# A change to a kernel

A Trainium2 kernel in raw Bass. Each change is traced through the code before it is run; then its result is given, and at the end why.

## The inputs

From the reference program:

~~~python
kernel_name = 'mk_gnn_resnorm_d4_gnn_r8_8fa63c'
~~~

The reference program's inputs, by name, type and shape:

~~~text
x: float32 [6250, 128]
src: int32 [106250]
dst: int32 [106250]
edge_attr_128: float32 [106250, 128]
edge_attr_16: float32 [106250, 16]
edge_attr_64: float32 [106250, 64]
L0_gnn_eps: float32 [4]
L0_gnn_W1: float32 [4, 128, 128]
L0_gnn_b1: float32 [4, 128]
L0_gnn_bn1_g: float32 [4, 128]
L0_gnn_bn1_b: float32 [4, 128]
L0_gnn_W2: float32 [4, 128, 128]
L0_gnn_b2: float32 [4, 128]
L0_gnn_bn2_g: float32 [4, 128]
L0_gnn_bn2_b: float32 [4, 128]
L0_gnn_obn_g: float32 [4, 128]
L0_gnn_obn_b: float32 [4, 128]
L0_gnn_ln_g: float32 [128]
L0_gnn_ln_b: float32 [128]
L0_gnn_fp_W1: float32 [128, 256]
L0_gnn_fp_b1: float32 [256]
L0_gnn_fp_ln1_g: float32 [256]
L0_gnn_fp_ln1_b: float32 [256]
L0_gnn_fp_W2: float32 [256, 128]
L0_gnn_fp_b2: float32 [128]
L0_gnn_fp_ln2_g: float32 [128]
L0_gnn_fp_ln2_b: float32 [128]
L1_gnn_W_S_w: float32 [128, 128]
L1_gnn_W_S_b: float32 [128]
L1_gnn_W_T_w: float32 [128, 128]
L1_gnn_W_T_b: float32 [128]
L1_gnn_T_w: float32 [128, 64]
L1_gnn_T_b: float32 [128]
L2_gnn_We: float32 [16, 128]
L2_gnn_be: float32 [128]
L2_gnn_W1: float32 [4, 128, 128]
L2_gnn_b1: float32 [4, 128]
L2_gnn_W2: float32 [4, 128, 128]
L2_gnn_b2: float32 [4, 128]
L2_gnn_gamma: float32 [4, 128]
L2_gnn_beta: float32 [4, 128]
L3_gnn_WQ: float32 [128, 128]
L3_gnn_WK: float32 [128, 128]
L3_gnn_WV: float32 [128, 128]
L3_gnn_WE: float32 [128, 128]
L3_gnn_bn_gamma: float32 [128]
L3_gnn_bn_beta: float32 [128]
~~~

## The kernel

This version passes the check below. Parts that the changes do not touch are left out, as marked.

~~~python
from contextlib import ExitStack
import numpy as np
import concourse.bass as bass
from concourse import mybir
F32, I32 = mybir.dt.float32, mybir.dt.int32
ALU, ACT = mybir.AluOpType, mybir.ActivationFunctionType
ds = bass.ds
N, E, D = 6250, 106250, 128
P = 128
LAYERS = 4
HEADS = 8
DH = D // HEADS
# ... lines 13 to 15 left out
TILES = -(-N // P)
BUCKETS = TILES + 1
NODES_PAD = BUCKETS * P
PER = 4
RING = 4
COLS = -(-E // (P * PER * RING)) * PER * RING
E_PAD = COLS * P
CHUNKS = (E + TILES * (P - 1)) // P + -(-(E_PAD - E) // P)
CHUNKS = -(-CHUNKS // (PER * RING)) * PER * RING
SLOTS = CHUNKS * P
LEAD = 3
LOOK = PER * RING
TCOLS = -(-CHUNKS // P)
GROUPS = CHUNKS // PER
TRIPS = GROUPS // RING
LOADS = COLS // PER // RING
TAIL = CHUNKS - COLS + PER
NT = 125
NTILES = N // NT
BLK = 2 * NT
NBLK = N // BLK
SLOTS_PS = 5
# ... lines 38 to 43 stand in the diff
    at, where = 0, {}
    for name, width in (("w1", LAYERS * D), ("w2", LAYERS * D), ("v1", LAYERS * D), ("v2", LAYERS * D),
                        ("f1", 2 * D), ("f2", 2 * D), ("ws", D), ("wt", D), ("we", D), ("kv", 2 * D), ("q", D)):
        where[name] = at
        at += width
    return where, at
def row_columns():
    at, where = 0, {}
    for name, width in (("ln_g", D), ("ln_b", D), ("f_b1", 2 * D), ("f_g1", 2 * D), ("f_h1", 2 * D),
                        ("f_b2", D), ("f_g2", D), ("f_h2", D), ("v_b2", LAYERS * D), ("gamma", LAYERS * D),
                        ("beta", LAYERS * D), ("eps", LAYERS)):
# ... lines 55 to 57 left out
def feature_columns():
    names = [f"{n}{l}" for n in ("b1", "bn1_g", "bn1_b", "b2", "bn2_g", "bn2_b", "obn_g", "obn_b", "v_b1")
             for l in range(LAYERS)] + ["s_b", "bn_g", "bn_b"]
    return {n: i for i, n in enumerate(names)}, len(names)
W_AT, W_N = weight_columns()
R_AT, R_N = row_columns()
# ... lines 64 to 107 left out
def rolled(eng, count, body):
    body(0, True)
    if count > 1:
        with eng.Fori(1, count) as i:
            body(i, False)
class Chain:
    def __init__(self, eng, sem):
        self.eng, self.sem, self.n, self.base, self.k = eng, sem, 0, None, 0
# ... lines 116 to 121 left out
    def wait(self):
        self.eng.wait_ge(self.sem, self.n if self.base is None else self.base + self.k)
    def link(self, ins):
        self.mark(ins)
        self.wait()
    def trip(self, i, per):
        self.base, self.k = self.n + i * per, 0
    def leave(self, trips, per):
        assert self.k == per, (self.k, per)
        self.n, self.base = self.n + trips * per, None
def program(nc, A):
    ctx = ExitStack()
    with ctx:
        def sb(name, shape, dt=F32):
            return ctx.enter_context(nc.sbuf_tensor(name, shape, dt))
        def sem(name):
            return ctx.enter_context(nc.semaphore(name))
        rec_d = nc.dram_tensor("rec_d", [SLOTS, REC_D], F32).ap()
        rec_s = nc.dram_tensor("rec_s", [SLOTS, REC_S], F32).ap()
        tile_row = {w: nc.dram_tensor(f"tile_row_{w}", [TCOLS, P], I32).ap() for w in "ds"}
        table = {"x": A["x"], "out": A["out"],
                 "xg": nc.dram_tensor("x_table", [N, D], F32).ap(),
                 "kv": nc.dram_tensor("kv_table", [N, 2 * D], F32).ap()}
        big = sb("big", [P, 5 * NODES_PAD])
        weights = sb("weights", [P, W_N])
        rows = sb("rows", [P, R_N])
        feats = sb("feats", [P, C_N])
        attr_w = sb("attr_w", [A64 + 2, D])
        ea_w = sb("ea_w", [A16 + 1, D])
        idx = {w: sb(f"idx_{w}", [P, CHUNKS + LOOK], I32) for w in "ds"}
        node = {w: sb(f"node_{w}", [P, CHUNKS + LOOK]) for w in "ds"}
        tile_at = sb("tile_at", [1, TCOLS * P], I32)
        packed = {w: sb(f"packed_{w}", [1, LEAD + TCOLS * P // PER], I32) for w in "ds"}
        last_chunk = {w: sb(f"last_chunk_{w}", [1, BUCKETS], I32) for w in "ds"}
        gath = sb("gath", [P, RING, PER, D])
        onehot = sb("onehot", [P, RING, PER, P])
        idx_ring = sb("idx_ring", [P, RING, PER], I32)
        q_ring = sb("q_ring", [P, RING, PER], I32)
# ... lines 160 to 165 stand in the diff
        mv = sb("mv", [P, NTILES * 3])
        mv3 = mv[:, :].rearrange("p (t s) -> p t s", s=3)
        scale = sb("scale", [P, NTILES])
        shift = sb("shift", [P, NTILES])
        eps1 = sb("eps1", [P, LAYERS])
        small_i = sb("small_i", [P, 2, BUCKETS], I32)
        ps = ctx.enter_context(nc.psum_tensor("ps", [P, 8, 512], F32))
        before = onehot[:, 0, 0, :]
        ones = onehot[:, 0, 1, :]
        small = onehot[:, 1, :, :].rearrange("p k e -> p (k e)")[:, 0:8 * BUCKETS]\
            .rearrange("p (a b) -> p a b", b=BUCKETS)
        small_pack, small_tile = (onehot[0:1, 2, k:k + 2, :].rearrange("p k e -> p (k e)")[:, 0:TCOLS * P // PER]
# ... lines 178 to 185 left out
        def row(name, width=D):
            name, l = name if isinstance(name, tuple) else (name, 0)
            at = R_AT[name] + l * D
            return rows[0:NT, at:at + width]
# ... lines 190 to 192 left out
        def part_of_big(shape, start=None):
            if start is not None:
                at[0] = start
            n = int(np.prod(shape[1:]))
            v = big[0:shape[0], at[0]:at[0] + n]
            at[0] += n
            assert at[0] <= 5 * NODES_PAD
            if len(shape) == 4:
                v = v.rearrange("p (a b c) -> p a b c", a=shape[1], b=shape[2])
            elif len(shape) == 3:
                v = v.rearrange("p (a b) -> p a b", a=shape[1])
            return v
        meta_d = part_of_big([P, COLS, 2], HT * NODES_PAD).bitcast(I32)
        pos_d = part_of_big([P, COLS]).bitcast(I32)
        key = {w: part_of_big([P, COLS]).bitcast(I32) for w in "ds"}
# ... lines 208 to 216 stand in the diff
        attr_t = part_of_big([P, RING, PER * P])
        a16_t = gath[0:A16 + 1, :, :, :].rearrange("p r k e -> p r (k e)")
        blank = part_of_big([P, REC_D], RE * NODES_PAD)
        blank_s = part_of_big([P, REC_S])
        meta_in = {"d": part_of_big([P, CHUNKS, 2], NA * NODES_PAD).bitcast(I32),
                   "s": part_of_big([P, CHUNKS, 2], HT * NODES_PAD).bitcast(I32)}
        attr_r = part_of_big([P, RING, PER, A64 + 2], RE * NODES_PAD)
        ea_r = part_of_big([P, RING, PER, D], HT * NODES_PAD)
        msg_r = part_of_big([P, RING, PER, D])
        kv_r = part_of_big([P, RING, PER, 2 * D], NA * NODES_PAD)
        eh_r = part_of_big([P, RING, PER, D])
        spare = sb("spare", [P, COLS * 3 + RING * PER * REC_S])
        meta_s = spare[:, 0:2 * COLS].rearrange("p (c m) -> p c m", m=2).bitcast(I32)
        pos_s = spare[:, 2 * COLS:3 * COLS].bitcast(I32)
        rec2 = spare[:, 3 * COLS:].rearrange("p (r k w) -> p r k w", r=RING, k=PER)
        sc_r = spare[:, 0:RING * PER * D].rearrange("p (r h d) -> p r h d", r=RING, d=DH)
# ... lines 233 to 238 stand in the diff
        dve_chain = sem("dve_chain")
        score_chain = sem("score_chain")
        totals_ready = sem("totals_ready")
        sums_ready = sem("sums_ready")
        tiles_ready = sem("tiles_ready")
        ranked = sem("ranked")
        moved = sem("moved")
        blank_s_done = sem("blank_s_done")
        blanked = sem("blanked")
        att_in = [sem(f"att_in{q}") for q in range(RING)]
        att2_in = [sem(f"att2_in{q}") for q in range(RING)]
        rec_mm, silu_done, rec_ready = sem("rec_mm"), sem("silu_done"), sem("rec_ready")
        rec2_ready = sem("rec2_ready")
        rec_out = [sem(f"rec_out{q}") for q in range(RING)]
        rec2_out = [sem(f"rec2_out{q}") for q in range(RING)]
# ... lines 254 to 259 stand in the diff
        gathered = {k: [sem(f"gathered_{k}{q}") for q in range(RING)] for k in ("sum", "attr", "msg", "attn")}
        turned, turned_in, q_rows = sem("turned"), sem("turned_in"), sem("q_rows")
        pads_zero = sem("pads_zero")
        hidden_full, hidden_free = sem("hidden_full"), sem("hidden_free")
        added = sem("added")
        ln_fifth = sem("ln_fifth")
        edge_in = {k: [sem(f"edge_in_{k}{q}") for q in range(RING)] for k in ("attr", "msg", "attn")}
# ... lines 267 to 274 left out
        def walk(eng, **mine):
            seen = {}
            stage = [0]
            def do(kind, *args):
                names = [kind, (kind, args[0])] if kind == "edges" else [kind]
# ... lines 280 to 309 left out
            return [[((x >> (6 * k)) & (63 * P)).with_bounds(min_val=0, max_val=NODES_PAD - P)
                     for k in range(PER)] for x in v]
        def onehots_before(n):
            return n["edges"] * (GROUPS + 1)
        src_of = {"sum": "d", "attr": "s", "msg": "d", "attn": "d"}
        @block.sync
        def _(sp):
# ... lines 317 to 327 stand in the diff
                sp.wait_ge(tiles_ready, k + 1)
                with nc.allow_non_contiguous_dma(reason="a few hundred values"):
                    sp.dma_start(tile_row[w].rearrange("k p -> p k"), small_i_tiles).then_inc(moved, 16)
                sp.wait_ge(moved, 32 * k + 16)
                sp.dma_start(tile_at[:, :], tile_row[w].rearrange("k p -> (k p)").unsqueeze(0)).then_inc(moved, 16)
                sp.wait_ge(moved, 32 * k + 32)
                r, b = (rec_d, blank) if w == "d" else (rec_s, blank_s)
                tail = (rd if w == "d" else rs)[:, CHUNKS - TAIL:CHUNKS, :]
                sp.dma_start(tail, b.unsqueeze(1).to_broadcast([P, TAIL, b.shape[1]])).then_inc(blanked, 16)
                with sp.Fori(0, BUCKETS) as i:
                    c = sp.value_load(last_chunk[w][0:1, ds(i, 1)], min_val=0, max_val=SLOTS - P)
                    sp.wait_ge(blanked, 16 * (BUCKETS + 1) * k + 16 * i + 16)
                    sp.dma_start(r[ds(c, P), :], b).then_inc(blanked, 16)
# ... lines 341 to 346 stand in the diff
                def trip(i, first):
                    for q in range(RING):
                        if not first:
                            sp.wait_ge(rec_ready, RING * i + q - RING + 1)
                        cols = ds((i * RING + q) * PER * P, PER * P)
                        sp.dma_start(attr_t[:, q, :], A["attr128_t"][:, cols]).then_inc(att_in[q], 16)
                        sp.dma_start(a16_t[:, q, :], A["attr16_t"][:, cols]).then_inc(att_in[q], 16)
                rolled(sp, LOADS, trip)
                for q in range(RING):
                    sp.wait_ge(rec_out[q], 16 * PER * LOADS)
                sp.wait_ge(ranked, 2)
                sp.nop(nofuse=True).then_inc(stage_done, 1)
            def load_attr64():
                a64 = A["attr64"].rearrange("(c p) w -> p c w", p=P)
                def trip(i, first):
                    for q in range(RING):
                        if not first:
                            sp.wait_ge(rec2_out[q], 16 * PER * i)
                        sp.dma_start(rec2[:, q, :, 0:A64], a64[:, ds((i * RING + q) * PER, PER), :])\
                          .then_inc(att2_in[q], 16)
                rolled(sp, LOADS, trip)
            def load_meta(n, w):
                if w == "d":
                    src = rd[:, :, 2 * D:REC_D]
                else:
                    for q in range(RING):
                        sp.wait_ge(rec2_out[q], 16 * PER * LOADS)
                    src = rs[:, :, A64 + 2:REC_S]
                sp.dma_start(meta_in[w], src.bitcast(I32)).then_inc(meta_loaded, 16)
            def edges(n, way, tab, l):
                if way == "sum":
                    if l == 0:
                        prepare("s")
                        sp.nop(nofuse=True).then_inc(blank_s_done, 1)
# ... lines 381 to 385 left out
                with sp.Fori(0, TRIPS) as i:
                    for q in range(RING):
                        sp.wait_ge(idx_ready, base + RING * i + q + 1)
# ... lines 389 to 391 left out
            sp.wait_ge(stage_done, total)
        @block.gpsimd
        def _(pool):
# ... lines 395 to 407 left out
            def scatter_d(n):
                def trip(i, first):
                    for q in range(RING):
                        pool.wait_ge(rec_ready, RING * i + q + 1)
                        pool.nop(nofuse=True)
                        for k in range(PER):
                            pool.indirect_dma_start(
                                rec_d, bass.IndirectOffsetOnAxis(ap=idx_ring[:, q, k:k + 1], axis=0),
                                rec[:, q, k, :], None).then_inc(rec_out[q], 16)
                rolled(pool, LOADS, trip)
            def scatter_s(start, trips):
                def trip(i, first):
                    for q in range(RING):
                        g = RING * i + q
                        if not first:
                            pool.wait_ge(rec2_out[q], 16 * PER * i)
                            pool.nop(nofuse=True)
                        pool.tensor_copy(rec2[:, q, :, A64 + 2:REC_S].bitcast(I32), meta_s[:, ds(g * PER, PER), :])
                        pool.tensor_copy(q_ring[:, q, :], pos_s[:, ds(g * PER, PER)]).then_inc(pool_step, 1)
                        pool.wait_ge(pool_step, 2 + g + 1)
                        pool.wait_ge(att2_in[q], 16 * (i + 1))
                        pool.nop(nofuse=True)
                        for k in range(PER):
                            pool.indirect_dma_start(
                                rec_s, bass.IndirectOffsetOnAxis(ap=q_ring[:, q, k:k + 1], axis=0),
                                rec2[:, q, k, :], None).then_inc(rec2_out[q], 16)
# ... lines 434 to 438 left out
            def edges(n, way, tab, l):
# ... lines 440 to 455 left out
        def _(pe):
# ... lines 457 to 461 left out
            def scatter_d(n):
                def trip(i, first):
                    for q in range(RING):
                        pe.wait_ge(att_in[q], 32 * i + 32)
                        if not first or q >= 2:
                            pe.wait_ge(rec_ready, RING * i + q - 1)
                        for k in range(PER):
                            c = slice(k * P, (k + 1) * P)
                            pe.matmul(ps[:, q % 2, c], attr_t[:, q, c], weight("we"), start=True, stop=True)
                            last = pe.matmul(ps[:, 2 + q % 2, c], a16_t[:, q, c], ea_w[:, :], start=True, stop=True)
                        last.then_inc(rec_mm, 1)
# ... lines 473 to 478 left out
            def edges_attn():
                def q_of(g, q, at_, base):
                    pe.wait_ge(onehot_ready, base + g + 1)
                    for k in range(PER):
                        last = pe.transpose(ps[:, 4 + q % 2, k * P:(k + 1) * P], onehot[:, q, k, :], ident[:, :])
                    last.then_inc(turned, 1)
                    pe.wait_ge(turned_in, g + 1)
                    for k in range(PER):
                        last = pe.matmul(ps[:, 6 + q % 2, k * P:(k + 1) * P], oht_r[:, q % 2, k, :],
                                         big[:, ds(at_[k] + RE * NODES_PAD, P)], start=True, stop=True)
                    last.then_inc(q_rows, 1)
                def sums(g, q):
                    pe.wait_ge(attn_ready, g + 1)
                    for k in range(PER):
# ... lines 493 to 496 left out
                        last = pe.matmul(ps[:, at2, c + P:c + 2 * P], gath[:, q, k, :], onehot[:, q, k, :],
                                         start=True, stop=True)
                    last.then_inc(seg_done, 1)
                return q_of, sums
            def edges(n, way, tab, l):
                base, done = onehots_before(n), n["edges", way]
                if way == "attn":
                    q_of, sums = edges_attn()
                    q_of(0, 0, tiles_of(mybir.EngineType.PE, "d", 0, 1)[0], base)
                    def trip(i, first):
                        at_ = tiles_of(mybir.EngineType.PE, "d", i * RING + 1, RING)
                        for q in range(RING):
                            q_of(i * RING + q + 1, (q + 1) % RING, at_[q], base)
                            if not (first and q == 0):
                                sums(i * RING + q - 1, (q - 1) % RING)
# ... lines 512 to 514 left out
                with pe.Fori(0, TRIPS) as i:
                    for q in range(RING):
                        pe.wait_ge(onehot_ready, base + RING * i + q + 1)
                        if way in ("sum", "attr"):
                            pe.wait_ge(gathered[way][q], 16 * PER * (done * TRIPS + i + 1))
                        if way == "attr":
                            pe.wait_ge(edge_in[way][q], 16 * (done * TRIPS + i + 1))
                        if way == "msg":
                            pe.wait_ge(msg_ready, done * GROUPS + RING * i + q + 1)
                        src = msg_r if way == "msg" else gath
                        for k in range(PER):
                            c = slice(k * P, (k + 1) * P)
                            last = pe.matmul(ps[:, q, c], src[:, q, k, :], onehot[:, q, k, :], start=True, stop=True)
                            if way == "attr":
                                last = pe.matmul(ps[0:A64 + 2, RING + q, c], attr_r[:, q, k, :], onehot[:, q, k, :],
                                                 start=True, stop=True)
                        last.then_inc(seg_done, 1)
            def blocks(n, one, fixed=False, ready=None):
                base = n["blocks"] * NBLK
                def sweep(i, first):
                    for s in range(SLOTS_PS):
# ... lines 536 to 539 left out
                        one(i * SLOTS_PS + s, s).then_inc(mm_full, 1)
# ... lines 541 to 545 left out
            def linear(n, terms, func, bias, dst, g, b):
                def one(j, s):
                    for t, (w, src) in enumerate(terms):
                        k = P if w != "attr" else A64 + 2
                        lhs = attr_w[:, :] if w == "attr" else weight(w[0], w[1] * D)
                        last = pe.matmul(ps[:, s, 0:BLK], lhs, T(src, rows_=k)[:, ds(j * BLK, BLK)],
# ... lines 552 to 554 left out
            def to_nat(n, src, dst):
                def one(j, s):
                    for k in range(2):
                        last = pe.transpose(ps[0:NT, s, k * D:(k + 1) * D], T(src)[:, j * BLK + k * NT:j * BLK + (k + 1) * NT],
# ... lines 559 to 561 left out
            def to_t(n, src, w, off, dst):
                def one(j, s):
                    for k in range(2):
                        last = pe.transpose(ps[:, s, k * NT:(k + 1) * NT],
# ... lines 566 to 569 left out
            def linear_nat(n, terms, w, bias, dst):
                def one(j, s):
                    for k in range(2):
                        for t, (src, name, off) in enumerate(terms):
                            last = pe.matmul(ps[0:NT, s, k * w:(k + 1) * w], T(src)[:, j * BLK + k * NT:j * BLK + (k + 1) * NT],
# ... lines 575 to 577 left out
            def norm_linear(n, src, mid, w, bias, g, b):
                def one(j, s):
                    return pe.matmul(ps[:, s, 0:BLK], weight(w[0], w[1] * D), T(mid)[:, ds(j * BLK, BLK)],
                                     start=True, stop=True)
                blocks(n, one, ready=lambda j: pe.wait_ge(act_blk, n["applied"] * NBLK + j + 1))
            def norm_out(n, src, dst, func, tab):
                def one(j, s):
                    for k in range(2):
                        last = pe.transpose(ps[0:NT, s, k * D:(k + 1) * D],
                                            T(XT)[:, j * BLK + k * NT:j * BLK + (k + 1) * NT], ident[:, :])
                    return last
                blocks(n, one, fixed=True, ready=lambda j: pe.wait_ge(added, n["norm_out"] * NBLK + j + 1))
            def layer_norm(n, b, w, g, h, relu, to, tab, have):
# ... lines 591 to 598 left out
                def one(j, s):
                    for k in range(2):
                        at_ = b * NODES_PAD + (2 * j + k) * w
                        last = pe.transpose(ps[:, s, k * NT:(k + 1) * NT], big[0:NT, at_:at_ + D], ident[0:NT, 0:NT])
                    return last
                blocks(n, one, fixed=True, ready=ready)
            def conv(n, l):
# ... lines 606 to 610 left out
                def one(j, s):
# ... lines 612 to 614 left out
                    for k in range(2):
                        last = pe.matmul(ps[0:NT, s, k * D:(k + 1) * D],
# ... lines 617 to 621 left out
            def q_tiles(n, src, dst):
                pe.wait_ge(pads_zero, 1)
                def one(j, s):
                    for k in range(2):
                        c = (2 * j + k) * P
                        last = pe.matmul(ps[:, s, k * P:(k + 1) * P], T(src, NODES_PAD)[:, c:c + P], weight("q"),
# ... lines 628 to 634 left out
        def _(act):
            def scatter_d(n):
                def trip(i, first):
                    for q in range(RING):
                        g = RING * i + q
                        act.wait_ge(rec_mm, g + 1)
                        if not first:
                            act.wait_ge(rec_out[q], 16 * PER * i)
                        act.activation(rec[:, q, :, 0:D], ps[:, q % 2, :].rearrange("p (k f) -> p k f", f=D), ACT.Copy)
                        act.activation(rec[:, q, :, D:2 * D], ps[:, 2 + q % 2, :].rearrange("p (k f) -> p k f", f=D),
                                       ACT.Silu)
                        act.copy(rec[:, q, :, 2 * D:REC_D].bitcast(I32), meta_d[:, ds(g * PER, PER), :])
                        act.copy(idx_ring[:, q, :], pos_d[:, ds(g * PER, PER)]).then_inc(rec_ready, 1)
                rolled(act, LOADS, trip)
            def edges(n, way, tab, l):
                done = n["edges", way]
                if way == "msg":
                    with act.Fori(0, TRIPS) as i:
                        for q in range(RING):
                            act.wait_ge(msg_sum, done * GROUPS + RING * i + q + 1)
                            act.activation(msg_r[:, q, :, :], msg_r[:, q, :, :], ACT.Relu).then_inc(msg_ready, 1)
                if way == "attn":
                    def turn(g, q):
# ... lines 658 to 671 stand in the diff
            def attend(n):
                root(n, mv[:, 1:2])
            def evacuate(n, one, end):
                base = n["blocks"] * NBLK
                with act.Fori(0, SWEEPS) as i:
                    for s in range(SLOTS_PS):
                        act.wait_ge(mm_full, base + SLOTS_PS * i + s + 1)
                        one(i * SLOTS_PS + s, s).then_inc(mm_free, 1)
                if end:
                    act.wait_ge(mm_free, base + NBLK)
                    act.nop(nofuse=True).then_inc(stage_done, 1)
            def linear(n, terms, func, bias, dst, g, b):
                base = n["blocks"] * NBLK
                evacuate(n, lambda j, s: act.activation(T(dst)[:, ds(j * BLK, BLK)], ps[:, s, 0:BLK], func,
                                                        bias=feat(bias)), g is None)
                if g is not None:
                    root(n, mv[:, 1:2])
            def to_nat(n, src, dst):
                evacuate(n, lambda j, s: act.activation(
                    big[0:NT, ds(dst * NODES_PAD + j * 2 * D, 2 * D)], ps[0:NT, s, 0:2 * D], ACT.Copy), True)
            def to_t(n, src, w, off, dst):
                evacuate(n, lambda j, s: act.activation(T(dst)[:, ds(j * BLK, BLK)], ps[:, s, 0:BLK], ACT.Copy), True)
            def apply(dst, src, func, j):
                act.activation(T(dst)[:, ds(j * BLK, BLK)], T(src)[:, ds(j * BLK, BLK)], func,
                               bias=shift[:, 0:1], scale=scale[:, 0:1]).then_inc(act_blk, 1)
# ... lines 697 to 704 left out
            FIFTH = NTILES // 5
# ... lines 706 to 709 left out
            def end_of(n, tab):
                if tab is not None:
                    act.wait_ge(fifth_stored, 16 * 5 * (n["io_fifths"] + 1))
                act.nop(nofuse=True).then_inc(stage_done, 1)
# ... lines 714 to 732 left out
            def layer_norm(n, b, w, g, h, relu, to, tab, have):
# ... lines 734 to 748 left out
                def fifth(i, first):
                    for k in range(FIFTH):
                        t = big[0:NT, ds(b * NODES_PAD + k * w + i * (FIFTH * w), w)]
                        last = act.activation(t, t, ACT.Identity, bias=shift[0:NT, ds(i * FIFTH + k, 1)],
                                              scale=scale[0:NT, ds(i * FIFTH + k, 1)])
                    last.then_inc(ln_part, 1)
# ... lines 755 to 762 left out
            def conv(n, l):
                for j in range(NBLK):
                    act.wait_ge(hidden_full, n["conv"] * NBLK + j + 1)
                    act.activation(T(HT)[:, j * BLK:(j + 1) * BLK], hid(j), ACT.Silu,
                                   bias=feat(f"v_b1{l}")).then_inc(hidden_free, 1)
            def q_tiles(n, src, dst):
                evacuate(n, lambda j, s: act.activation(T(dst, NODES_PAD)[:, ds(j * 2 * P, 2 * P)],
                                                        ps[:, s, 0:2 * P], ACT.Copy), True)
            def store(n, b, tab, w):
                act.dma_start(table[tab].rearrange("(t p) w -> p t w", p=NT), nat(b, w)).then_inc(io_done, 16)
                act.wait_ge(io_done, 16 * (n["io"] + 1))
                act.nop(nofuse=True).then_inc(stage_done, 1)
            def load_x(n, b):
                act.dma_start(nat(b), A["x"].rearrange("(t p) w -> p t w", p=NT)).then_inc(io_done, 16)
                act.wait_ge(io_done, 16 * (n["io"] + 1))
                act.nop(nofuse=True).then_inc(stage_done, 1)
            walk(act, scatter_d=scatter_d, edges=edges, linear=linear, to_nat=to_nat, to_t=to_t,
                 norm_apply=norm_apply, norm_linear=norm_linear, norm_out=norm_out, layer_norm=layer_norm,
                 attend=attend, conv=conv, q_tiles=q_tiles, store=store, load_x=load_x)
        @block.vector
# ... lines 783 to 798 stand in the diff
                    last = dve.memset(node[w][:, CHUNKS:], -1.0)
                last.then_inc(stage_done, 1)
            def rank(n, w):
                k = "ds".index(w)
                meta = meta_d if w == "d" else meta_s
                ch.link(dve.tensor_single_scalar(tile_i, key[w], 7, ALU.arith_shift_right))
# ... lines 805 to 815 stand in the diff
                ch.link(dve.tensor_copy(small_i[:, 0, :], small[:, 1, :]))
                ch.link(dve.tensor_single_scalar(small_i[:, 1, :], small_i[:, 0, :], 7, ALU.arith_shift_right))
                ch.link(dve.tensor_copy(small[:, 2, :], small_i[:, 1, :]))
                ch.link(dve.tensor_tensor_scan(small[:, 3, :], ones[:, 0:BUCKETS], small[:, 2, :], 0.0,
                                               ALU.mult, ALU.add))
                ch.link(dve.tensor_tensor(small[:, 4, :], small[:, 3, :], small[:, 2, :], ALU.subtract))
                ch.link(dve.scalar_tensor_tensor(small[:, 5, :], small[:, 4, :], float(P), ps[:, 7, 0:BUCKETS],
                                                 ALU.mult, ALU.add))
                ch.link(dve.tensor_scalar(small[:, 5, :], small[:, 5, :], -1.0, None, ALU.add))
                ch.link(dve.tensor_scalar(small[:, 6, :], small[:, 3, :], -1.0, 0.0, ALU.add, ALU.max))
                dve.tensor_scalar(last_chunk[w][:, :], small[0:1, 6, :], float(P), None, ALU.mult)
                for c in range(TCOLS):
                    ch.link(dve.tensor_scalar(small[:, 7, c:c + 1], part[:, :], float(c * P), None, ALU.add))
                    ch.link(dve.tensor_scalar(small[:, 1, :], small[:, 4, :], small[:, 7, c:c + 1], 0.0, ALU.is_le,
# ... lines 830 to 845 stand in the diff
                acc = small_pack
                ch.link(dve.tensor_copy(acc, four[:, :, PER - 1]))
                for k in reversed(range(PER - 1)):
                    ch.link(dve.tensor_copy(small_tile, four[:, :, k]))
                    ch.link(dve.scalar_tensor_tensor(acc, acc, 64.0, small_tile, ALU.mult, ALU.add))
                dve.tensor_copy(packed[w][:, LEAD:], acc)
                dve.wait_ge(meta_loaded, 16 * ("ds".index(w) + 1))
                dve.tensor_copy(idx[w][:, 0:CHUNKS], meta_in[w][:, :, 0])
                dve.tensor_copy(node[w][:, 0:CHUNKS], meta_in[w][:, :, 1]).then_inc(stage_done, 1)
            def edges(n, way, tab, l):
                w, done = src_of[way], n["edges", way]
                for q in range(RING):
                    dve.tensor_copy(idx_ring[:, q, :], idx[w][:, q * PER:(q + 1) * PER]).then_inc(idx_ready, 1)
                if way == "sum":
                    dve.tensor_scalar(T(AC), T(XT), eps1[:, l:l + 1], None, ALU.mult)
# ... lines 861 to 865 left out
                ch.link(dve.memset(T(AC, NODES_PAD)[:, N:], 0.0))
# ... lines 867 to 871 left out
                def add(g, q, at_, between=()):
                    dve.wait_ge(seg_done, n["edges"] * GROUPS + g + 1)
                    if way in ("sum", "attr"):
                        free(g, q)
                    for k in range(PER):
                        c = slice(k * P, (k + 1) * P)
                        ch.wait()
# ... lines 879 to 893 left out
                def one_hots(g, q):
                    dve.tensor_tensor(onehot[:, q, :, :], iota[:, :].unsqueeze(1).to_broadcast([P, PER, P]),
                                      node[w][:, ds(g * PER, PER)].unsqueeze(2).to_broadcast([P, PER, P]),
                                      ALU.is_equal).then_inc(onehot_ready, 1)
                def message(i, q):
                    dve.wait_ge(gathered[way][q], 16 * PER * (done * TRIPS + i + 1))
                    dve.wait_ge(edge_in[way][q], 16 * (done * TRIPS + i + 1))
                    dve.tensor_tensor(msg_r[:, q, :, :], gath[:, q, :, :], ea_r[:, q, :, :], ALU.add)\
                       .then_inc(msg_sum, 1)
                def times_q(i, q):
                    dve.wait_ge(gathered[way][q], 16 * PER * (i + 1))
                    dve.wait_ge(q_rows, i * RING + q + 1)
                    sch.mark(dve.tensor_tensor(gath[:, q, :, :], kv_r[:, q, :, 0:D],
                                               ps[:, 6 + q % 2, :].rearrange("p (k f) -> p k f", f=D), ALU.mult))
                def times_eh(i, q):
                    dve.wait_ge(edge_in[way][q], 16 * (i + 1))
                    sch.wait()
                    sch.mark(dve.tensor_tensor(gath[:, q, :, :], gath[:, q, :, :], eh_r[:, q, :, :], ALU.mult))
                def head_sums(q):
                    sch.wait()
                    sch.mark(dve.tensor_reduce(heads[:, q, :], gath[:, q, :, :].rearrange("p k (h d) -> p (k h) d", d=DH),
                                               mybir.AxisListType.X, ALU.add))
                def clamp(q):
                    sch.wait()
                    dve.tensor_scalar(heads[:, q, :], heads[:, q, :], -5.0 * DH ** 0.5, 5.0 * DH ** 0.5,
                                      ALU.max, ALU.min).then_inc(score_ready, 1)
                def times_scores(g, q):
                    ch.wait()
                    dve.wait_ge(exp_done, g + 1)
                    sc = sc_r[:, q, :, :].rearrange("p (k h) d -> p k (h d)", k=PER)
                    dve.tensor_tensor(gath[:, q, :, :], kv_r[:, q, :, D:2 * D], sc, ALU.mult).then_inc(attn_ready, 1)
                def free_read(g, q):
                    if way == "attn":
                        dve.wait_ge(attn_ready, g + 1)
# ... lines 928 to 934 stand in the diff
                        sch.trip(i, 3 * RING)
                    if not first:
                        ch.k -= lag * adds
                    at_ = tiles_of(mybir.EngineType.DVE, w, i * RING - lag, RING)
# ... lines 939 to 946 stand in the diff
                            if not (first and q == 0):
                                steps.append(lambda: free_read(g - 1, before_q))
                        elif way == "msg":
                            steps = [lambda: one_hots(g + 1, (q + 1) % RING), lambda: message(i, q), lambda: None,
                                     lambda: free_read(g, q)]
                        else:
                            steps = [lambda: one_hots(g + 1, (q + 1) % RING)]
                        if first and q < lag:
                            for step in steps:
                                step()
                        else:
                            add(g - lag, (q - lag) % RING, at_[q], steps)
                rolled(dve, TRIPS, trip)
                ch.k += lag * adds
                ch.leave(TRIPS, RING * adds)
                ch.n -= lag * adds
                at_ = tiles_of(mybir.EngineType.DVE, w, GROUPS - lag, lag)
                last = lambda: None
                if way == "attn":
                    sch.leave(TRIPS, 3 * RING)
                    last = lambda: times_scores(GROUPS - 1, RING - 1)
# ... lines 968 to 971 left out
                ch.wait()
                dve.nop(nofuse=True).then_inc(stage_done, 1)
            def bn_finish(n, g, b):
                ch.link(dve.bn_aggr(mv[:, 0:2], stats[:, 0:NBLK * 6]))
                dve.tensor_scalar(mv[:, 1:2], mv[:, 1:2], EPS, None, ALU.add).then_inc(var_ready, 1)
# ... lines 977 to 981 left out
            def linear(n, terms, func, bias, dst, g, b):
# ... lines 983 to 990 left out
                ch.wait()
                bn_finish(n, g, b)
            def norm_apply(n, src, dst, func, then):
# ... lines 994 to 998 left out
                ch.wait()
                bn_finish(n, *then)
            def norm_linear(n, src, mid, w, bias, g, b):
                base = n["blocks"] * NBLK
                with dve.Fori(0, SWEEPS) as i:
                    ch.trip(i, SLOTS_PS)
                    for s in range(SLOTS_PS):
                        d = T(src)[:, ds(s * BLK + i * (SLOTS_PS * BLK), BLK)]
                        dve.wait_ge(mm_full, base + SLOTS_PS * i + s + 1)
                        dve.tensor_scalar(d, ps[:, s, 0:BLK], feat(bias), None, ALU.add).then_inc(mm_free, 1)
# ... lines 1009 to 1011 left out
                ch.wait()
                bn_finish(n, g, b)
            def norm_out(n, src, dst, func, tab):
                with dve.Fori(0, NBLK) as j:
                    dve.wait_ge(act_blk, n["applied"] * NBLK + j + 1)
                    x = T(XT)[:, ds(j * BLK, BLK)]
                    dve.tensor_tensor(x, x, T(dst)[:, ds(j * BLK, BLK)], ALU.add).then_inc(added, 1)
            def q_tiles(n, src, dst):
                dve.memset(T(src, NODES_PAD)[:, N:], 0.0).then_inc(pads_zero, 1)
            def conv(n, l):
# ... lines 1022 to 1037 left out
                ch.wait()
                dve.nop(nofuse=True).then_inc(stage_done, 1)
            def linear_nat(n, terms, w, bias, dst):
                base = n["blocks"] * NBLK
                with dve.Fori(0, SWEEPS) as i:
                    for s in range(SLOTS_PS):
# ... lines 1044 to 1048 left out
                        else:
                            ins = dve.tensor_tensor(d.rearrange("p (t w) -> p t w", w=w),
# ... lines 1051 to 1054 left out
                dve.nop(nofuse=True).then_inc(stage_done, 1)
            def layer_norm(n, b, w, g, h, relu, to, tab, have):
                if not have:
# ... lines 1058 to 1063 left out
                    ch.wait()
# ... lines 1065 to 1072 left out
                dve.tensor_scalar(sq, sq, EPS, None, ALU.add).then_inc(var_ready, 1)
# ... lines 1074 to 1078 left out
                for i in range(5):
# ... lines 1080 to 1084 left out
                    last = dve.tensor_tensor(x, x, row(h, w).unsqueeze(1).to_broadcast([NT, k, w]), ALU.add)
                    if relu:
                        ch.link(last)
                        last = dve.tensor_scalar(x, x, 0.0, None, ALU.max)
                    last.then_inc(ln_fifth, 1)
                if to is None and tab is None:
                    if g is not None:
                        dve.wait_ge(ln_fifth, 5 * n["scaled"] + 5)
                    dve.nop(nofuse=True).then_inc(stage_done, 1)
            def add_(n, a, b):
                dve.tensor_tensor(nat(a), nat(a), nat(b), ALU.add).then_inc(stage_done, 1)
            def copy(n, a, b):
                dve.tensor_copy(nat(a), nat(b)).then_inc(stage_done, 1)
            def attend(n):
# ... lines 1099 to 1107 left out
                ch.wait()
                bn_finish(n, "bn_g", "bn_b")
            walk(dve, setup=setup, rank=rank, scatter_d=scatter_d, load_meta=load_meta,
                 edges=edges, linear=linear, norm_apply=norm_apply, norm_linear=norm_linear, norm_out=norm_out,
                 linear_nat=linear_nat, layer_norm=layer_norm, add=add_, copy=copy, attend=attend, conv=conv,
                 q_tiles=q_tiles)
def kernel(**inputs):
# ... lines 1115 to 1129 left out
    src, dst = g["src"], g["dst"]
    if src.dtype != np.int32:
        src, dst = src.astype(np.int32), dst.astype(np.int32)
# ... lines 1133 to 1157 left out
    A = {k: nc.dram_tensor(f"in_{k}", v.shape, mybir.dt.from_np(v.dtype), kind="ExternalInput").ap()
         for k, v in arrays.items()}
    A["out"] = nc.dram_tensor("out", (N, D), F32, kind="ExternalOutput").ap()
# ... lines 1161 to 1163 left out
~~~

## The check

Each version is built for the chip and then run in the instruction-level simulator with its race detector on. The run must end, and the outputs must be finite and agree with the reference within bounds. A version can fail by a data race, a semaphore race, a deadlock, NaN or inf, wrong values, a read of memory that it has not written, or a refusal by the build. The simulator fills memory that was never written with NaN and refuses most reads of bytes that still belong to an earlier tile.

## Change 1, to the kernel above

~~~diff
--- before.py
+++ after.py
@@ -38,6 +38,7 @@
 SWEEPS = NBLK // SLOTS_PS
 REC_D = D + D + 2
 REC_S = A64 + 2 + 2
+STEP = 10
 PARTS = (8, 8, 8)
 XT, HT, AC, NA, RE = range(5)
 def weight_columns():
@@ -160,6 +161,7 @@
         heads = sb("heads", [P, RING, PER * HEADS])
         iota = sb("iota", [P, P])
         part = sb("part", [P, 1])
+        one = sb("one", [P, 1])
         ident = sb("ident", [P, P])
         stats = sb("stats", [P, NTILES * 6])
         st3 = stats[0:NT, :].rearrange("p (t s) -> p t s", s=6)
@@ -208,9 +210,8 @@
         val = {w: part_of_big([P, COLS]).bitcast(I32) for w in "ds"}
         tile_i = part_of_big([P, COLS]).bitcast(I32)
         tile_f = part_of_big([P, COLS])
-        equal = part_of_big([P, COLS])
-        count = part_of_big([P, COLS])
-        match = part_of_big([P, COLS])
+        equal = [part_of_big([P, COLS]) for _ in range(2)]
+        count = [part_of_big([P, COLS]) for _ in range(2)]
         pos_f = part_of_big([P, COLS])
         ones_c = part_of_big([P, COLS])
         rec = part_of_big([P, RING, PER, REC_D])
@@ -233,6 +234,7 @@
         oht_r = spare[:, RING * PER * D:RING * PER * D + 2 * PER * P].rearrange("p (r k e) -> p r k e", r=2, k=PER)
         pos = {"d": pos_d, "s": pos_s}
         stage_done = sem("stage_done")
+        keys_in = sem("keys_in")
         loaded = sem("loaded")
         consts = sem("consts")
         pool_step = sem("pool_step")
@@ -254,6 +256,7 @@
         meta_loaded = sem("meta_loaded")
         idx_ready = sem("idx_ready")
         onehot_ready = sem("onehot_ready")
+        distances = sem("distances")
         msg_sum, msg_ready = sem("msg_sum"), sem("msg_ready")
         attn_ready, score_ready, exp_done = sem("attn_ready"), sem("score_ready"), sem("exp_done")
         seg_done = sem("seg_done")
@@ -317,11 +320,13 @@
             rd = rec_d.rearrange("(c p) w -> p c w", p=P)
             rs = rec_s.rearrange("(c p) w -> p c w", p=P)
             def setup(n):
+                for w, name in (("d", "dst"), ("s", "src")):
+                    sp.dma_start(key[w], A[f"{name}_key"]).then_inc(keys_in, 16)
+                for w, name in (("d", "src"), ("s", "dst")):
+                    sp.dma_start(val[w], A[f"{name}_val"]).then_inc(keys_in, 16)
                 for dst, src in ((T(XT), A["x_t"]), (weights[:, :], A["weights"]), (feats[:, :], A["feats"]),
                                  (rows[:, :], A["rows"].partition_broadcast(P)),
-                                 (attr_w[:, :], A["attr_w"]), (ea_w[:, :], A["ea_w"]),
-                                 (key["d"], A["dst_key"]), (key["s"], A["src_key"]),
-                                 (val["d"], A["src_val"]), (val["s"], A["dst_val"])):
+                                 (attr_w[:, :], A["attr_w"]), (ea_w[:, :], A["ea_w"])):
                     sp.dma_start(dst, src).then_inc(loaded, 16)
             def prepare(w):
                 k = "ds".index(w)
@@ -341,6 +346,7 @@
                 sp.wait_ge(blanked, 16 * (BUCKETS + 1) * (k + 1))
             def rank(n, w):
                 prepare(w)
+                sp.wait_ge(loaded, 16 * 6)
                 sp.wait_ge(ranked, 1)
                 sp.nop(nofuse=True).then_inc(stage_done, 1)
             def scatter_d(n):
@@ -658,14 +664,28 @@
                         act.wait_ge(turned, g + 1)
                         act.activation(oht_r[:, q % 2, :, :], ps[:, 4 + q % 2, :].rearrange("p (k e) -> p k e", e=P),
                                        ACT.Copy).then_inc(turned_in, 1)
+                    def one_hots(g, q, wait):
+                        if wait:
+                            act.wait_ge(seg_done, n["edges"] * GROUPS + g - RING + 1)
+                        for k in range(PER):
+                            last = act.activation(onehot[:, q, k, :], iota[:, :], ACT.Abs, scale=-1.0,
+                                                  bias=node["d"][:, ds(g * PER + k, 1)])
+                        last.then_inc(distances, 1)
+                        act.wait_ge(distances, g + 1)
+                        act.activation(onehot[:, q, :, :], onehot[:, q, :, :], ACT.Relu, bias=one[:, 0:1], scale=-1.0)\
+                           .then_inc(onehot_ready, 1)
+                    one_hots(0, 0, False)
+                    one_hots(1, 1, False)
                     turn(0, 0)
-                    with act.Fori(0, TRIPS) as i:
+                    def trip(i, first):
                         for q in range(RING):
+                            one_hots(i * RING + q + 2, (q + 2) % RING, not (first and q < 2))
                             turn(i * RING + q + 1, q + 1)
                             act.wait_ge(score_ready, RING * i + q + 1)
                             act.activation(sc_r[:, q, :, :], heads[:, q, :].unsqueeze(2)
                                            .to_broadcast([P, PER * HEADS, DH]), ACT.Exp, scale=1.0 / DH ** 0.5)\
                                .then_inc(exp_done, 1)
+                    rolled(act, TRIPS, trip)
             def root(n, v):
                 act.wait_ge(var_ready, n["norms"] + 1)
                 act.activation(v, v, ACT.Sqrt).then_inc(std_ready, 1)
@@ -783,16 +803,15 @@
         def _(dve):
             ch, sch = Chain(dve, dve_chain), Chain(dve, score_chain)
             def setup(n):
-                dve.wait_ge(loaded, 16 * 10)
+                dve.wait_ge(keys_in, 16 * 4)
                 dve.wait_ge(consts, 5)
                 ch.mark(dve.memset(blank, 0.0))
                 ch.link(dve.memset(blank_s, 0.0))
                 dve.memset(blank[:, REC_D - 1:REC_D].bitcast(I32), P)
                 dve.memset(blank_s[:, REC_S - 1:REC_S].bitcast(I32), P)
                 dve.memset(ones_c, 1.0)
+                dve.memset(one[:, :], 1.0)
                 dve.memset(rec2[:, :, :, A64:A64 + 2], 1.0)
-                eps = rows[:, R_AT["eps"]:R_AT["eps"] + LAYERS]
-                dve.tensor_scalar(eps1[:, :], eps, 1.0, None, ALU.add)
                 for w in "ds":
                     dve.memset(idx[w][:, CHUNKS:], 0)
                     dve.memset(packed[w][:, 0:LEAD], 0)
@@ -805,11 +824,13 @@
                 ch.link(dve.tensor_copy(tile_f, tile_i))
                 dve.tensor_single_scalar(meta[:, :, meta.shape[2] - 1], key[w], P - 1, ALU.bitwise_and)
                 dve.tensor_copy(meta[:, :, 0], val[w])
-                with dve.Fori(0, BUCKETS) as b:
-                    ch.trip(b, 1)
-                    ch.link(dve.tensor_scalar(equal, tile_f, iota[:, ds(b, 1)], 0.0, ALU.is_equal, ALU.add,
-                                              accum_out=small[:, 0, ds(b, 1)]))
-                ch.leave(BUCKETS, 1)
+                with dve.Fori(0, BUCKETS // STEP) as i:
+                    ch.trip(i, STEP)
+                    for k in range(STEP):
+                        b = i * STEP + k
+                        ch.link(dve.tensor_scalar(equal[k % 2], tile_f, iota[:, ds(b, 1)], 0.0, ALU.is_equal, ALU.add,
+                                                  accum_out=small[:, 0, ds(b, 1)]))
+                ch.leave(BUCKETS // STEP, STEP)
                 dve.memset(pos_f, 0.0).then_inc(totals_ready, 1)
                 dve.wait_ge(sums_ready, k + 1)
                 ch.link(dve.tensor_scalar(small[:, 1, :], ps[:, 6, 0:BUCKETS], float(P - 1), None, ALU.add))
@@ -830,16 +851,17 @@
                                               ALU.add, accum_out=small[:, 2, c:c + 1]))
                 ch.link(dve.tensor_scalar(small[:, 7, 0:TCOLS], small[:, 2, 0:TCOLS], -1.0, float(P), ALU.add, ALU.mult))
                 dve.tensor_copy(small_i_tiles, small[:, 7, 0:TCOLS]).then_inc(tiles_ready, 1)
-                for_b = 4
-                with dve.Fori(0, BUCKETS) as b:
-                    ch.trip(b, for_b)
-                    ch.link(dve.tensor_scalar(equal, tile_f, iota[:, ds(b, 1)], None, ALU.is_equal))
-                    ch.link(dve.tensor_tensor_scan(count, ones_c, equal, small[:, 5, ds(b, 1)], ALU.mult, ALU.add))
-                    ch.link(dve.tensor_tensor(match, equal, count, ALU.mult))
-                    ch.link(dve.tensor_tensor(pos_f, pos_f, match, ALU.add))
-                ch.leave(BUCKETS, for_b)
+                with dve.Fori(0, BUCKETS // STEP) as i:
+                    ch.trip(i, 3 * STEP)
+                    for k in range(STEP):
+                        b, e, c = i * STEP + k, equal[k % 2], count[k % 2]
+                        ch.link(dve.tensor_scalar(e, tile_f, iota[:, ds(b, 1)], None, ALU.is_equal))
+                        ch.link(dve.tensor_tensor_scan(c, ones_c, e, small[:, 5, ds(b, 1)], ALU.mult, ALU.add))
+                        ch.link(dve.copy_predicated(pos_f, e.bitcast(I32), c))
+                ch.leave(BUCKETS // STEP, 3 * STEP)
                 dve.tensor_copy(pos[w], pos_f).then_inc(ranked, 1)
             def scatter_d(n):
+                dve.tensor_scalar(eps1[:, :], rows[:, R_AT["eps"]:R_AT["eps"] + LAYERS], 1.0, None, ALU.add)
                 rank(n, "s")
             def load_meta(n, w):
                 four = tile_at[:, :].rearrange("p (g k) -> p g k", k=PER)
@@ -928,7 +950,8 @@
                     else:
                         dve.wait_ge(msg_sum, done * GROUPS + g + 1)
                     free(g, q)
-                one_hots(0, 0)
+                if way != "attn":
+                    one_hots(0, 0)
                 def trip(i, first):
                     ch.trip(i, RING * adds)
                     if way == "attn":
@@ -939,8 +962,8 @@
                     for q in range(RING):
                         g, before_q = i * RING + q, (q - 1) % RING
                         if way == "attn":
-                            steps = [lambda: one_hots(g + 1, (q + 1) % RING), lambda: times_q(i, q),
-                                     lambda: times_eh(i, q), lambda: head_sums(q)]
+                            steps = [lambda: times_q(i, q), lambda: times_eh(i, q), lambda: None,
+                                     lambda: head_sums(q)]
                             if not (first and q == 0):
                                 steps.append(lambda: times_scores(g - 1, before_q))
                             steps.append(lambda: clamp(q))
~~~

### Trace

1. Hunks in order.
 - `STEP = 10` is a new module constant.
 - `one` is a new `[P, 1]` SBUF tensor.
 - In `big`, `equal`, `count` and `match` (3 × COLS) become two `equal` and two `count` (4 × COLS); later views up to `attr_t` shift.
 - New semaphores are `keys_in` and `distances`.
 - SP `setup` issues the four key and value loads first, on `keys_in`; six loads remain on `loaded`.
 - SP `rank` gains `sp.wait_ge(loaded, 16 * 6)`.
 - ACT `edges` for "attn" builds one-hots with Abs and Relu, and its loop becomes `rolled`.
 - DVE `setup` waits on `keys_in`, writes `one`, and drops `eps1`.
 - DVE `rank` unrolls both bucket loops by STEP; `copy_predicated` replaces multiply and add.
 - DVE `scatter_d` writes `eps1`.
 - DVE "attn" no longer issues one-hots, and its step list is reordered.

2. Constants. TILES = 49, BUCKETS = 50, NODES_PAD = 6400. COLS = 52·16 = 832. CHUNKS starts at 112473 // 128 + 2 = 880, already a multiple of 16. GROUPS = 220, TRIPS = 55, LOADS = 52, TCOLS = 7. BUCKETS // STEP = 5 with no remainder, so the unrolled loops visit b = 0..49: trip 0 gives 0..9, trip 2 gives 20..29, trip 4 gives 40..49. No bucket is missed.

3. Does the shift in `big` collide? From 6400: `meta_d` ends at 8064, `pos_d` 8896, keys 10560, values 12224, `tile_i` 13056, `tile_f` 13888, `equal` 15552, `count` 17216, `pos_f` 18048, `ones_c` 18880, `rec` (16·258 = 4128) 23008, `attr_t` 25056. `blank` starts at RE·6400 = 25600. The `start` argument of `blank` resets the cursor, and 25056 is below it, so the views used together stay disjoint.

4. SBUF total in bytes. `big` 128000, `weights` 13312, `rows` at least 11792, `spare` 14336 (with A64 = 64), `gath` and `onehot` 16384, `idx` and `node` 14336, `tile_at` 3584, `packed` 1816, and about 5900 for the small tensors: near 209.4 thousand against about 212,800. Some widths are in left-out lines. The growth is one `[P, 1]` tensor of 4 bytes, plus padding if any. The slack is about 3.4 KB, so the addition fits on these figures.

5. Setup loads. Four DMAs on `keys_in` reach 64, and DVE waits `16 * 4`, the full count of all four, which is the form the Trainium skill's DMA page requires. `loaded` reaches 96 from six DMAs, and SP waits `16 * 6` before its `rank` increment of `stage_done`. So consumers of `weights` and `rows` are held to the end of the rank stage rather than of setup. `eps1` now reads `rows` in `scatter_d`, after that stage; the stage gate itself is in the left-out lines of `walk`.

6. DVE `rank`, name by name. The function opens with `k = "ds".index(w)`, so k = 0 for "d" and 1 for "s". The old count loop bound `b` only. The new one reads `with dve.Fori(0, BUCKETS // STEP) as i:` and inside it `for k in range(STEP):`. Does that loop touch the function's `k`? It is a plain `for` statement, not a comprehension, in the same function scope. It therefore rebinds `k`, and after it k = 9 whichever table is being ranked.

7. What reads `k` afterwards? The diff's context shows, two lines after `ch.leave(BUCKETS // STEP, STEP)`:
 `dve.memset(pos_f, 0.0).then_inc(totals_ready, 1)`
 `dve.wait_ge(sums_ready, k + 1)`
 The emitted wait is now `sums_ready >= 10`. Before the change it was 1 for "d" and 2 for "s". `Fori` traces its body once, so no run-time value restores `k`; it is a Python integer when the wait is emitted.

8. Can `sums_ready` reach 10? Its increments are in left-out lines. The old thresholds 1 and 2 follow one sum per rank, answering one `totals_ready` per rank. In rank "d" DVE has published totals once, so PE can answer once, giving 1. The second rank's totals come from DVE itself, in `scatter_d`, after this same wait. Nothing printed raises the semaphore nine more times.

9. Who is stuck with DVE? SP `prepare("d")` waits `tiles_ready >= 1`, incremented by DVE at `small_i_tiles`, past the stuck wait. SP `rank` then waits `ranked >= 1`, also later on DVE. Their `stage_done` increments do not come, so the other engines stop at the stage gate. There is no timing in this: the wait stands in the first rank stage on every schedule.

10. The remaining rank code. `ch.trip(i, STEP)` with ten links satisfies `leave(5, 10)`; `3 * STEP` with three links times ten satisfies 30. `copy_predicated(pos_f, e.bitcast(I32), c)` takes a mask of 0x3F800000 or 0, and each column matches one bucket, so the result equals the old sum of products. All its operands are SBUF from partition 0, so the quadrant warning on the Vector engine page is not met.

11. The ACT one-hots. |node − iota| followed by Relu(1 − x) gives 1 on equality and 0 for any other integer distance. Pad columns of −1 give distances of at least 1, hence 0. `one` is written by DVE in setup, long before. Each group's Abs writes are followed by `act.wait_ge(distances, g + 1)` before the in-place Relu. For reuse of a slot, group g waits `seg_done` for g − 4: group 4 waits for `n["edges"] * GROUPS` + 1.

12. The last ACT trip builds group 54·4 + 3 + 2 = 221, reading `node` columns up to 887 of 896, in bounds. That makes 222 increments of `onehot_ready`, where `onehots_before` counts 221 per pass. It would matter only if another edge pass followed "attn"; the stage list is left out. The run does not get that far in any case.

13. Weighing. The rebinding of `k` to 9 makes DVE wait for `sums_ready >= 10` in the first rank, while one increment is due. That is certain on every schedule and precedes everything in "attn". The build sees legal instructions, so the forecast is a run that starts and then stalls with DVE, SP and the stage gate waiting for ever.

Verdict before the run: it deadlocks (chance of passing: 3 in 100).

### Result

The version deadlocked.

~~~text
DeadlockException: Deadlock detected!
simulate(): machine quiescent with 17 timeline(s) still parked — deadlock:
  core 0 I-11638: parked on SemWait { wait: SyncWait { sync_type: semaphore, id: 108, ant_name: Some("sums_ready"), wait_mode: sem_ge_imm, wait_value: Some(10), wait_reg: None }, receive_overhead_ns: 7 }
  core 0 I-2241: parked on SemWait { wait: SyncWait { sync_type: semaphore, id: 100, ant_name: Some("stage_done"), wait_mode: sem_ge_imm, wait_value: Some(2), wait_reg: None }, receive_overhead_ns: 12 }
  core 0 I-6498: parked on SemWait { wait: SyncWait { sync_type: semaphore, id: 100, ant_name: Some("stage_done"), wait_mode: sem_ge_imm, wait_value: Some(2), wait_reg: None }, receive_overhead_ns: 4 }
[cut]
~~~

## Trying a fix

Steps 6 to 8 found this fault: I-11638 is parked on `sums_ready` with `wait_value: Some(10)`, which is `k + 1` with `k` left at 9 by `for k in range(STEP):`. The two printed waits for 2 on `stage_done` follow from it. The STEP loops need a name of their own.

~~~diff
--- before.py
+++ after.py
@@ -827,7 +827,7 @@
                 with dve.Fori(0, BUCKETS // STEP) as i:
                     ch.trip(i, STEP)
-                    for k in range(STEP):
-                        b = i * STEP + k
-                        ch.link(dve.tensor_scalar(equal[k % 2], tile_f, iota[:, ds(b, 1)], 0.0, ALU.is_equal, ALU.add,
+                    for u in range(STEP):
+                        b = i * STEP + u
+                        ch.link(dve.tensor_scalar(equal[u % 2], tile_f, iota[:, ds(b, 1)], 0.0, ALU.is_equal, ALU.add,
                                                   accum_out=small[:, 0, ds(b, 1)]))
                 ch.leave(BUCKETS // STEP, STEP)
@@ -854,6 +854,6 @@
                 with dve.Fori(0, BUCKETS // STEP) as i:
                     ch.trip(i, 3 * STEP)
-                    for k in range(STEP):
-                        b, e, c = i * STEP + k, equal[k % 2], count[k % 2]
+                    for u in range(STEP):
+                        b, e, c = i * STEP + u, equal[u % 2], count[u % 2]
                         ch.link(dve.tensor_scalar(e, tile_f, iota[:, ds(b, 1)], None, ALU.is_equal))
                         ch.link(dve.tensor_tensor_scan(c, ones_c, e, small[:, 5, ds(b, 1)], ALU.mult, ALU.add))
~~~

With `u` in both STEP loops, `k` stays 0 for "d" and 1 for "s", so the waits on `sums_ready` are for 1 and 2 again. The patch changes no buffer and no increment. The risk is in what the stall hid: `copy_predicated`, the one-hots on ACT, and the surplus increment of `onehot_ready`, which matters only if an edge pass follows "attn". The single-use counts of "attn" make it likely the last, so a pass is the likelier outcome. Chance of passing: 82 in 100.

The patched version passed the check.

The run confirms that `u` in both loops lets the check pass; the patched version was not run on a chip. The patch cures the fault and gives up nothing of the change. The second rename is not proven needed: no printed line of `rank` reads `k` after that loop. Single-use counts show that "attn" runs once, not that it is the last edge pass; that part of the forecast guesses at left-out lines.

## Why change 1 failed

The rule is Python's scoping, read from the code: a plain `for` rebinds a name of its function, and a threshold built from that name becomes an immediate. Before the change the loops bound `b`, and the second used `for_b`, so the table index survived. A chip would be harmed too: the wait is an immediate in the program, and the Trainium skill's page on debugging hangs lists unsatisfiable semaphore waits as a cause. No chip run is shown.

The trace in hindsight. The forecast was right. Steps 6 and 7 decided it, and the message repeats their threshold. Step 8 leaned on left-out lines for who raises `sums_ready`; the result settles that it does not reach 10. Step 9's stall at the stage gate is borne out by the two `stage_done` waits for 2. Step 4's space total rested partly on left-out widths; the build succeeded, so it fits. Step 12 left open 222 increments of `onehot_ready` against 221 counted; the patched version keeps the same ACT code and passed. Step 10's `copy_predicated` and step 11's Relu one-hots were not reached in the failing run; they passed in the patched version.

To carry over. When a loop in a kernel builder is unrolled with a Python `for`, check that its variable is not already a name of the same function whose old value later code, such as a semaphore threshold, still needs.
